# A change to a kernel

A Trainium2 kernel in raw Bass. Each change is traced through the code before it is run; then its result is given, and at the end why.

## The inputs

From the reference program:

~~~python
kernel_name = 'mk_decoder_postln_d2_seqx_r4_3f0a8c'
~~~

The reference program's inputs, by name, type and shape:

~~~text
x: float32 [8, 256, 512]
ctx_1024: float32 [8, 256, 256]
fside_BxSx2_0: float32 [8, 256, 2]
mask_BxS2_bf1: bool [8, 256]
L0_attn_Wq: float32 [2048, 512]
L0_attn_Wkv: float32 [256, 512]
L0_attn_Wkvh: float32 [32, 512]
L0_attn_Wg: float32 [32, 512]
L0_attn_Wout: float32 [512, 2048]
L0_xattn_Wq: float32 [512, 512]
L0_xattn_Wkv: float32 [256, 1024]
L0_xattn_Wout: float32 [512, 512]
L0_xattn_bout: float32 [512]
L0_ffn_gate_w: float32 [8, 512]
L0_ffn_w_up: float32 [1408, 512]
L0_ffn_w_gate: float32 [1408, 512]
L0_ffn_w_down: float32 [512, 1408]
L0_ffn_up_A: float32 [8, 16, 512]
L0_ffn_up_B: float32 [8, 1408, 16]
L0_ffn_gate_A: float32 [8, 16, 512]
L0_ffn_gate_B: float32 [8, 1408, 16]
L0_ffn_down_A: float32 [8, 16, 1408]
L0_ffn_down_B: float32 [8, 512, 16]
L1_attn_Wq: float32 [512, 512]
L1_attn_Wk: float32 [512, 128]
L1_attn_Wv: float32 [512, 128]
L1_attn_Wo: float32 [512, 512]
L1_attn_bo: float32 [512]
L1_xattn_Wq: float32 [512, 2048]
L1_xattn_Wk: float32 [256, 1024]
L1_xattn_Wv: float32 [256, 1024]
L1_xattn_Wo: float32 [2048, 512]
L1_ffn_w1: float32 [2048, 512]
L1_ffn_g1: float32 [512]
L1_ffn_w2: float32 [2048, 512]
L1_ffn_g2: float32 [512]
L1_ffn_w3: float32 [512, 2048]
L1_ffn_g3: float32 [2048]
~~~

## The kernel

This version passes the check below. Parts that the changes do not touch are left out, as marked.

~~~python
from contextlib import ExitStack
import numpy as np
import concourse.bass as bass
from concourse import mybir
F32 = mybir.dt.float32
F16 = mybir.dt.float16
BF16 = mybir.dt.bfloat16
U8 = mybir.dt.uint8
U32 = mybir.dt.uint32
ALU = mybir.AluOpType
ACT = mybir.ActivationFunctionType
X_AXIS = mybir.AxisListType.X
P = 128
B = 8
N = 256
NT = N // P
E = 512
# ... lines 18 to 73 left out
def three(pe, out, a_hi, a_lo, b_hi, b_lo, first, last):
    pe.matmul(out, a_hi, b_hi, start=first, stop=False, skip_group_check=True)
    pe.matmul(out, a_hi, b_lo, start=False, stop=False, skip_group_check=True)
    return pe.matmul(out, a_lo, b_hi, start=False, stop=last, skip_group_check=True)
def load_and_split(nc, sc, G, pieces):
# ... lines 79 to 92 left out
    with nc.Block() as block:
# ... lines 94 to 96 left out
        def _(sp):
            for i, (src, hi, lo, p, k, n) in enumerate(flat):
# ... lines 99 to 102 left out
        def _(act):
            for i, (src, hi, lo, p, k, n) in enumerate(flat):
# ... lines 105 to 107 left out
        def _(dve):
            for i, (src, hi, lo, p, k, n) in enumerate(flat):
                dve.wait_ge(hi_done, i + 1)
                dve.tensor_tensor(lo, staged(i, p, k, n), hi, ALU.subtract).then_inc(lo_done, 1)
class Lasting:
    def __init__(self, nc, stack):
        self.nc, self.stack = nc, stack
    def sem(self, name):
        return self.stack.enter_context(self.nc.semaphore(name))
class Feed:
    def __init__(self, sc, name, stage, items, thr=None, mask=None, first=None):
        self.stage, self.items, self.ring, self.thr, self.mask = stage, items, stage.shape[1], thr, mask
        self.first, self.alone = first, first.shape[1] if first is not None else 0
        self.landed = [sc.sem(f"{name}_landed{i}") for i in range(self.alone + self.ring)]
        self.high_done, self.done = sc.sem(f"{name}_high"), sc.sem(f"{name}_done")
        self.masked = sc.sem(f"{name}_masked") if mask is not None else None
        self.signed = sc.sem(f"{name}_signed") if mask is not None else None
        self.fetched = self.high_at = self.low_at = self.masks = self.signs = 0
        self.highs = [sum(k in ("split", "sign") for k, *_ in items[:i + 1]) for i in range(len(items))]
    def staged(self, i):
        src = self.items[i][1]
        p, k, n = src.shape
        if i < self.alone:
            return self.first[0:p, i, 0:k * n].rearrange("p (k n) -> p k n", k=k)
        return self.stage[0:p, (i - self.alone) % self.ring, 0:k * n].rearrange("p (k n) -> p k n", k=k)
    def arrival(self, i):
        if i < self.alone:
            return self.landed[i], 16
        turn, slot = divmod(i - self.alone, self.ring)
# ... lines 137 to 158 left out
    def low(self, dve, n):
        for i in range(self.low_at, self.low_at + n):
            kind, src, hi, lo = self.items[i]
            raw = self.staged(i)
            if kind == "sum":
                self.has_landed(dve, i)
                last = dve.tensor_reduce(lo, raw.rearrange("p k (a n) -> p (k a) n", n=256), X_AXIS, ALU.add,
# ... lines 166 to 202 left out
def x_low(dve, b, s, xT, banks):
    for n in range(NT if b < B else 0):
        after(dve, s.x_hi, b, n + 1)
        at = slice(n * P, (n + 1) * P)
        dve.tensor_tensor(xT[1][:, :, at], banks[n][:, :].rearrange("p (k t) -> p k t", k=KE), xT[0][:, :, at],
                          ALU.subtract).then_inc(s.x_lo.handle, 1)
def x_counters(sc, s):
    s.x_turned = sc.counter("x_turned", NT)
    s.x_hi = sc.counter("x_hi", NT)
    s.x_lo = sc.counter("x_lo", NT)
def add_and_norm(dve, s, b, n, y, y_ready, G, steps, scale=None):
    add_and_measure(dve, s, b, n, y, y_ready, G, steps, scale)
    normalize(dve, s, b, n, G)
def add_and_measure(dve, s, b, n, y, y_ready, G, steps, scale=None):
# ... lines 217 to 219 left out
    if scale is None:
# ... lines 221 to 241 left out
def attn0(nc, G, W):
    H, D = 16, 128
    QC = 4
    HC = H // QC
    NPB = 3
    AT_X, AT_KV, AT_GATES, AT_KVH = (-14, -14), -12, -10, -6
# ... lines 248 to 250 left out
    FIRST, LAST = AT_X[0], (B - 1) * H + NORM + 3
    with Scope(nc, "a0", G.low) as sc:
# ... lines 253 to 257 left out
        qT = [sc.sb(f"qT{i}", [P, H, N], F16) for i in range(2)]
        kT = [sc.sb(f"kT{i}", [P, H, N], F16) for i in range(2)]
        oT = qT
# ... lines 261 to 274 left out
        kvh = sc.sb("kvh", [2 * H, N], F32)
        kvh_t = sc.sb("kvh_t", [P, 2, NT, 2 * H], F32)
        prob_at = sc.at
        prob = sc.sb("prob", [P, NPB, NT, N], F32)
        sums = sc.sb("sums", [P, NPB, NT], F32)
        inv = sc.sb("inv", [P, NPB, NT], F32)
        negmax = sc.sb("negmax", [P, NPB, NT], F32)
        pT = [sc.sb(f"pT{i}", [P, 2, NT, N], F16) for i in range(2)]
        tables = Tables(nc, sc, G, W, G.c0.rope, prob_at)
        own = Feed(sc, "own", place(nc, "a0_ring", [P, 4, 1024], F32, TOP - 5 * 4096),
                   split_pieces(kt_view(W["L0_attn_WkvT"]), wkv[0], wkv[1], KE, 2 * D)
                   + split_pieces(kt_view(W["L0_attn_WhT"]), wgh[0], wgh[1], KE, 4 * H)
                   + split_pieces(kt_view(W["L0_attn_WqT"]), wq[0], wq[1], 2, E)
                   + split_pieces(kt_view(W["L0_attn_WoutT"]), wo[0], wo[1], 2, E))
# ... lines 289 to 295 stand in the diff
        s.v_hi, s.k_parts, s.k_ready = sc.sem("v_hi"), sc.sem("k_parts"), sc.sem("k_ready")
        s.g_act, s.g_copied, s.g_sum, s.g_exp = sc.sem("g_act"), sc.sem("g_copied"), sc.sem("g_sum"), sc.sem("g_exp")
        s.kvh_ready, s.kvh_t_ready = sc.sem("kvh_ready"), sc.sem("kvh_t_ready")
        s.q_parts, s.q_ready, s.kh_ready = sc.sem("q_parts"), sc.sem("q_ready"), sc.sem("kh_ready")
        s.q_hi, s.q_lo = sc.sem("q_hi"), sc.sem("q_lo")
        s.t_ready, s.t_hi, s.t_lo = sc.sem("t_ready"), sc.sem("t_hi"), sc.sem("t_lo")
        s.s_ready, s.m_ready, s.e_ready, s.i_ready = (
            sc.sem("s_ready"), sc.sem("m_ready"), sc.sem("e_ready"), sc.sem("i_ready"))
# ... lines 304 to 308 left out
        def due(t, places, shift=0):
            out = []
            for i, at in enumerate(places):
                b, rest = divmod(t - shift - at, H)
                if rest == 0 and 0 <= b < B:
                    out.append((b, i))
            return out
        def head(t, lag):
            return t - lag if 0 <= t - lag < B * H else None
        def turns(t):
            out = [("k", b, i) for b, i in due(t, AT_K)]
            if head(t, TURN_P) is not None:
                out.append(("p", *divmod(head(t, TURN_P), H)))
            return out
        def uses(t):
            return ([("x", b, i) for b, i in due(t, AT_X)] + [("kv", b, i) for b, i in due(t, (AT_KV,))]
                    + [("gates", b, i) for b, i in due(t, (AT_GATES,))] + [("kvh", b, i) for b, i in due(t, (AT_KVH,))]
                    + [("q", b, i) for b, i in due(t, AT_Q)])
        turn_no = {key: i for i, key in enumerate(k for t in range(FIRST, LAST) for k in turns(t))}
        use_order = [k for t in range(FIRST, LAST) for k in uses(t)]
        use_no = {key: i for i, key in enumerate(use_order)}
        def bank_free(no):
            kind, b, i = use_order[no]
            return {"x": (s.x_lo, NT * b + i + 1), "kv": (s.k_parts, b + 1), "gates": (s.g_copied, b + 1),
                    "kvh": (s.kvh_t_ready, b + 1), "q": (s.q_parts, 8 * b + i + 1)}[kind]
        def bank(key):
            return XB[use_no[key] % 2]
        def turn_bank(key):
            return TB[turn_no[key] % 2]
        def rows4(ap):
            return ap.rearrange("p (h d) -> p h d", h=HC)
        def heads2(ap):
            return ap.rearrange("p (h n) -> p h n", h=2)
        with nc.Block() as block:
            @block.sync
            def _(sp):
# ... lines 345 to 364 left out
            def _(pool):
                def add_q(b, j):
                    no = 8 * b + j
                    pool.wait_ge(s.q_parts, no + 1)
                    pool.tensor_tensor(q_rot[:, no % 2, :], q_cos[:, :], q_sin[:, :], ALU.add).then_inc(s.q_ready, 1)
                def low_q(b, j):
                    no = 8 * b + j
                    pool.wait_ge(s.q_hi, no + 1)
                    pool.tensor_tensor(qT[1][:, 2 * j:2 * j + 2, :], heads2(q_rot[:, no % 2, :]),
                                       qT[0][:, 2 * j:2 * j + 2, :], ALU.subtract).then_inc(s.q_lo, 1)
                def head_keys(b, j):
                    c, n = divmod(j, NT)
                    no = 8 * b + j
# ... lines 378 to 380 left out
                    if no >= 2:
                        before = divmod(no - 2, 8)
                        pool.wait_ge(s.t_ready, turn_no["k", before[0], before[1]] + 1)
                    pool.tensor_tensor(rows4(kh_rows[:, no % 2, :]),
# ... lines 385 to 387 left out
                def weigh(a):
                    r = a % NPB
                    pool.wait_ge(s.i_ready, a + 1)
                    pool.tensor_tensor(prob[:, r, 0, 0:P], prob[:, r, 0, 0:P], inv[:, r, 0:1].broadcast_to([P, P]),
                                       ALU.mult)
                    pool.tensor_tensor(prob[:, r, 1, :], prob[:, r, 1, :], inv[:, r, 1:2].broadcast_to([P, N]), ALU.mult)\
# ... lines 394 to 398 left out
                for t in range(FIRST, LAST):
                    for b, j in due(t, AT_K, -1):
                        head_keys(b, j)
                    if head(t, 1) is not None:
                        weigh(head(t, 1))
                    for b, j in due(t, AT_Q, SPLIT_Q):
                        low_q(b, j)
                    for b, j in due(t, AT_Q):
                        add_q(b, j)
                    for b, n in due(t, (NORM, NORM)):
                        rstd(b, n)
            @block.tensor
            def _(pe):
                def turn(key, blocks):
                    no = turn_no[key]
                    if no >= 2:
                        pe.wait_ge(s.t_lo, no - 1)
# ... lines 416 to 418 left out
                def turn_k(b, j):
                    no = 8 * b + j
                    pe.wait_ge(s.kh_ready, no + 1)
                    T = turn_bank(("k", b, j))
                    turn(("k", b, j), [(T[:, i * P:(i + 1) * P], kh_rows[:, no % 2, i * P:(i + 1) * P])
                                       for i in range(HC)])
                def turn_p(a):
                    key = ("p", *divmod(a, H))
                    T, pr = turn_bank(key), prob[:, a % NPB, :, :]
                    pe.wait_ge(s.p_ready, a + 1)
                    turn(key, [(T[:, 0:P], pr[:, 0, 0:P]), (T[:, P:2 * P], pr[:, 1, 0:P]),
                               (T[:, 3 * P:4 * P], pr[:, 1, P:2 * P])])
                def make_free(key):
                    no = use_no[key]
                    if no >= 2:
                        pe.wait_ge(*bank_free(no - 2))
                def turn_x(b, n):
                    key = ("x", b, n)
                    make_free(key)
                    pe.wait_ge(x_in[b], 16)
                    for k in range(KE):
                        last = pe.transpose(bank(key)[:, k * P:(k + 1) * P], G.x[:, b * NT + n, k * P:(k + 1) * P],
                                            G.ident[:, :])
                    last.then_inc(s.x_ready, 1)
                def keys_values(b):
                    key, r = ("kv", b, 0), b % 2
                    pe.wait_ge(s.x_lo, NT * (b + 1))
                    make_free(key)
                    if b == 0:
                        pe.wait_ge(own.done, 1)
                    for n in range(NT):
                        rows = slice(n * P, (n + 1) * P)
                        for k in range(KE):
                            last = three(pe, bank(key)[:, n * 2 * D:(n + 1) * 2 * D], xT[0][:, r, k, rows],
                                         xT[1][:, r, k, rows], wkv[0][:, k, :], wkv[1][:, k, :], k == 0, k == KE - 1)
                    last.then_inc(s.x_ready, 1)
                def gates(b):
                    key, r = ("gates", b, 0), b % 2
                    make_free(key)
                    if b == 0:
                        pe.wait_ge(own.done, 2)
                    for i in range(2):
                        at = slice(i * 2 * H, (i + 1) * 2 * H)
                        for k in range(KE):
                            last = three(pe, bank(key)[0:2 * H, i * N:(i + 1) * N], wgh[0][:, k, at], wgh[1][:, k, at],
                                         xT[0][:, r, k, :], xT[1][:, r, k, :], k == 0, k == KE - 1)
                    last.then_inc(s.x_ready, 1)
                def turn_kvh(b):
                    key = ("kvh", b, 0)
                    pe.wait_ge(s.kvh_ready, b + 1)
                    make_free(key)
                    for n in range(NT):
                        last = pe.transpose(bank(key)[:, n * 2 * H:(n + 1) * 2 * H], kvh[:, n * P:(n + 1) * P],
                                            G.ident[0:2 * H, 0:2 * H])
                    last.then_inc(s.x_ready, 1)
                def queries(b, j):
                    key, r = ("q", b, j), b % 2
                    make_free(key)
                    if b == 0 and j % 2 == 0:
                        pe.wait_ge(own.done, 2 + 2 * (j // 2 + 1))
                    for i in range(2):
                        cols = slice((2 * j + i) * D, (2 * j + i + 1) * D)
                        for k in range(KE):
                            last = three(pe, bank(key)[:, i * N:(i + 1) * N], wq[0][:, k, cols], wq[1][:, k, cols],
                                         xT[0][:, r, k, :], xT[1][:, r, k, :], k == 0, k == KE - 1)
# ... lines 484 to 491 stand in the diff
                    if h % 2 == 0:
# ... lines 493 to 501 stand in the diff
                    b, h = divmod(a, H)
                    if a:
                        pe.wait_ge(s.o_lo, a)
                    pe.wait_ge(s.t_lo, turn_no["p", b, h] + 1)
                    for m in range(NT):
                        cols = slice(m * P, N)
                        last = three(pe, O[:, cols], v[0][:, b % 2, m, :], v[1][:, b % 2, m, :],
                                     pT[0][:, a % 2, m, cols], pT[1][:, a % 2, m, cols], m == 0, m == NT - 1)
                    last.then_inc(s.o_ready, 1)
                def project(a):
                    b, h = divmod(a, H)
# ... lines 513 to 515 left out
                    for n in range(NT):
                        if h == 0 and b:
                            pe.wait_ge(s.y_read, NT * (b - 1) + n + 1)
                        last = three(pe, Y[n][:, :], oT[0][:, h, n * P:(n + 1) * P], oT[1][:, h, n * P:(n + 1) * P],
# ... lines 520 to 522 left out
                for t in range(FIRST, LAST):
                    if head(t, 0) is not None:
                        scores(head(t, 0))
                    for b, j in due(t, AT_K):
                        turn_k(b, j)
                    for lag in (WO + 1, WO):
                        if t % 2 == 0 and head(t, lag) is not None:
                            project(head(t, lag))
                    if head(t, TURN_P) is not None:
                        turn_p(head(t, TURN_P))
                    for b, n in due(t, AT_X):
                        turn_x(b, n)
                    for b, _ in due(t, (AT_KV,)):
                        keys_values(b)
                    for b, _ in due(t, (AT_GATES,)):
                        gates(b)
                    for b, _ in due(t, (AT_KVH,)):
                        turn_kvh(b)
                    for b, j in due(t, AT_Q):
                        queries(b, j)
                    if head(t, PV) is not None:
                        pv(head(t, PV))
            @block.scalar
            def _(act):
# ... lines 547 to 549 left out
                def hi_p(a):
                    b, h = divmod(a, H)
                    T = turn_bank(("p", b, h))
                    act.wait_ge(s.t_ready, turn_no["p", b, h] + 1)
                    if a >= 2:
                        act.wait_ge(s.o_ready, a - 1)
                    for m in range(NT):
                        last = act.mul(pT[0][:, a % 2, m, m * P:N], T[:, m * N + m * P:(m + 1) * N],
                                       kvh_t[:, b % 2, m, H + h:H + h + 1])
                    last.then_inc(s.t_hi, 1)
                def expo(a):
                    r = a % NPB
# ... lines 562 to 570 stand in the diff
                    act.copy(oT[0][:, a % H, :], O[:, 0:N]).then_inc(s.o_hi, 1)
                def made(key):
                    act.wait_ge(s.x_ready, use_no[key] + 1)
                    return bank(key)
                for t in range(FIRST, LAST):
                    for b, j in due(t, AT_K):
                        c, n = divmod(j, NT)
                        turned(("k", b, j), kT[0][:, c * HC:(c + 1) * HC, n * P:(n + 1) * P])
                    if head(t, 0) is not None:
                        expo(head(t, 0))
                    for b, _ in due(t, (AT_GATES,), 2):
                        act.wait_ge(s.g_sum, b + 1)
                        act.activation(g_fac[:, :], g_cum[:, 0:N], ACT.Exp).then_inc(s.g_exp, 1)
                    if head(t, TURN_P) is not None:
                        hi_p(head(t, TURN_P))
                    for b, j in due(t, AT_Q, SPLIT_Q):
                        no = 8 * b + j
                        act.wait_ge(s.q_ready, no + 1)
                        act.copy(qT[0][:, 2 * j:2 * j + 2, :], heads2(q_rot[:, no % 2, :])).then_inc(s.q_hi, 1)
                    for b, n in due(t, AT_X):
# ... lines 591 to 593 left out
                    for b, _ in due(t, (AT_KV,)):
                        ps = made(("kv", b, 0))[:, :].rearrange("p (n d) -> p n d", n=NT)
                        act.copy(v[0][:, b % 2, :, :], ps[:, :, D:2 * D]).then_inc(s.v_hi, 1)
                    for b, _ in due(t, (AT_GATES,)):
                        ps = made(("gates", b, 0))
# ... lines 599 to 602 left out
                        act.activation(g_abs[:, :], g_abs[:, :], ACT.Exp, scale=-1.0).then_inc(s.g_act, 1)
                        act.wait_ge(s.g_act, 3 * b + 2)
                        act.activation(g_log[:, :], g_abs[:, :], ACT.Ln, bias=1.0).then_inc(s.g_act, 1)
                    if head(t, PV) is not None:
                        hi_o(head(t, PV))
# ... lines 608 to 612 left out
            def _(dve):
                dve.memset(g_cum[:, 0:1], 0.0)
                chained = [0]
                def step(ins):
                    chained[0] += 1
                    ins.then_inc(s.chain, 1)
                    dve.wait_ge(s.chain, chained[0])
                def low(key, out_lo, out_hi):
                    dve.wait_ge(s.t_hi, turn_no[key] + 1)
                    dve.tensor_tensor(out_lo, turn_bank(key)[:, :].rearrange("p (k t) -> p k t", k=HC), out_hi,
                                      ALU.subtract).then_inc(s.t_lo, 1)
                def rowmax(a):
                    r = a % NPB
# ... lines 626 to 633 stand in the diff
                    if a >= NPB:
                        dve.wait_ge(s.p_ready, a - NPB + 1)
                    dve.reciprocal(inv[:, a % NPB, :], sums[:, a % NPB, :]).then_inc(s.i_ready, 1)
                def lo_p(a):
                    b, h = divmod(a, H)
                    T, r = turn_bank(("p", b, h)), a % 2
# ... lines 640 to 643 left out
                                                        ALU.mult, ALU.subtract)
                    last.then_inc(s.t_lo, 1)
                def lo_o(a):
                    dve.wait_ge(s.o_hi, a + 1)
                    dve.tensor_tensor(oT[1][:, a % H, :], O[:, 0:N], oT[0][:, a % H, :], ALU.subtract)\
                        .then_inc(s.o_lo, 1)
                def rotate_q(b, j):
                    key, no, half = ("q", b, j), 8 * b + j, D // 2
                    dve.wait_ge(s.x_ready, use_no[key] + 1)
                    if no:
                        dve.wait_ge(s.q_ready, no)
                    ps, cos, sin = heads2(bank(key)[:, :]), heads2(q_cos[:, :]), heads2(q_sin[:, :])
                    dve.tensor_tensor(cos, ps, rope_q[:, 0:1, :].broadcast_to([P, 2, N]), ALU.mult)
                    dve.tensor_tensor(sin[0:half], ps[half:D], rope_q[half:D, 1:2, :].broadcast_to([half, 2, N]), ALU.mult)
                    dve.tensor_tensor(sin[half:D], ps[0:half], rope_q[0:half, 1:2, :].broadcast_to([half, 2, N]), ALU.mult)\
                        .then_inc(s.q_parts, 1)
                def rotate_k(b):
                    ps = bank(("kv", b, 0))[:, :].rearrange("p (n d) -> p n d", n=NT)
# ... lines 662 to 669 left out
                    dve.tensor_tensor(k_part[:, 1, :, D // 2:D], ps[:, :, 0:D // 2], rope_k[:, 1, :, D // 2:D], ALU.mult)\
                        .then_inc(s.k_parts, 1)
                    dve.wait_ge(s.k_parts, b + 1)
# ... lines 673 to 676 left out
                def add_y(b, n):
                    dve.wait_ge(s.y_ready, NT * b + n + 1)
                    dve.tensor_tensor(G.r[:, n, :], Y[n][:, :], G.x[:, b * NT + n, :], ALU.add).then_inc(s.y_read, 1)
# ... lines 680 to 689 left out
                for t in range(FIRST, LAST):
                    if head(t, 0) is not None:
                        rowmax(head(t, 0))
                    for b, j in due(t, AT_K):
                        c, n = divmod(j, NT)
                        at = (slice(None), slice(c * HC, (c + 1) * HC), slice(n * P, (n + 1) * P))
                        low(("k", b, j), kT[1][at], kT[0][at])
                    if head(t, 1) is not None:
                        invert(head(t, 1))
                    for b, _ in due(t, (AT_GATES,), 1):
                        dve.wait_ge(s.g_act, 3 * b + 3)
                        dve.wait_ge(s.g_copied, b + 1)
# ... lines 702 to 705 left out
                    for b, _ in due(t, (AT_GATES,), 3):
                        dve.wait_ge(s.g_exp, b + 1)
                        step(dve.tensor_tensor(g_fac[:, :], g_raw[:, 0, :], g_fac[:, :], ALU.mult))
                        dve.tensor_tensor_scan(kvh[:, :], G.ones[0:2 * H, :], g_fac[:, :], 0.0, ALU.mult, ALU.add)\
                            .then_inc(s.kvh_ready, 1)
                    if head(t, TURN_P) is not None:
                        lo_p(head(t, TURN_P))
                    for b, n in due(t, (NORM - 1, NORM - 1)):
                        add_y(b, n)
                    for b, n in due(t, AT_X):
                        dve.wait_ge(s.x_hi, NT * b + n + 1)
                        at = slice(n * P, (n + 1) * P)
                        dve.tensor_tensor(xT[1][:, b % 2, :, at],
                                          bank(("x", b, n))[:, :].rearrange("p (k t) -> p k t", k=KE),
                                          xT[0][:, b % 2, :, at], ALU.subtract).then_inc(s.x_lo, 1)
                    for b, _ in due(t, (AT_KV,)):
                        rotate_k(b)
                    for b, _ in due(t, (AT_GATES,)):
                        dve.wait_ge(s.g_act, 3 * b + 1)
                        dve.tensor_copy(g_raw[:, :, :], bank(("gates", b, 0))[0:2 * H, :]
                                        .rearrange("p (i t) -> p i t", i=2)).then_inc(s.g_copied, 1)
                    for b, _ in due(t, (AT_KVH,)):
                        dve.wait_ge(s.x_ready, use_no["kvh", b, 0] + 1)
                        dve.tensor_copy(kvh_t[:, b % 2, :, :], bank(("kvh", b, 0))[:, 0:NT * 2 * H]
                                        .rearrange("p (n h) -> p n h", n=NT)).then_inc(s.kvh_t_ready, 1)
                    for b, j in due(t, AT_Q):
                        rotate_q(b, j)
                    if head(t, PV) is not None:
                        lo_o(head(t, PV))
                    if t in OWN:
                        own.low(dve, OWN[t])
# ... lines 737 to 740 left out
                    for b, n in due(t, (NORM, NORM)):
                        measure(b, n)
                    for b, n in due(t, (NORM + 1, NORM + 1)):
                        normal(b, n)
class Tables:
    TWO_PI_HI, TWO_PI_LO = 6.28125, 2 * np.pi - 6.28125
    ROUND = float(1.5 * 2 ** 23)
    def __init__(self, nc, lasting, G, W, rope, at):
# ... lines 749 to 752 left out
        self.ang, self.turns, self.trig = (place(nc, f"tab_{name}", [P, 2, B * NT, 8], F32, at + 128 + 1024 * i)
                                           for i, name in enumerate(("ang", "turns", "trig")))
# ... lines 755 to 790 left out
def small_attention(nc, G, W, tag, H, D, KVH, causal, from_ctx, bias_dram, at, w, low, fed=None):
# ... lines 792 to 795 left out
    VW = D + 1
    NG = 4
    GH = H // NG
    GB = GH // HB
    NPX, NPH = 3, 6
    NV = 2 if from_ctx else 3
    PIECES = 3 if causal else 2
    EW = 3 * P if causal else 2 * N
# ... lines 804 to 807 left out
    with Scope(nc, tag, low) as sc:
        wq, wkv, wo = w.wq, w.wkv, w.wo
        cT, rope, own = (w.cT, w.rope, w.feed) if from_ctx else (None, None, None)
        bias = sc.sb("bias", [P, E], F32)
# ... lines 812 to 819 left out
        prob = sc.sb("prob", [P, NPX, EW], F32)
# ... lines 821 to 826 left out
        SB, ST, OB, PB = G.psS, G.psT, G.psO, G.psP
# ... lines 828 to 839 left out
        kv_kinds = (("k", 0), ("k", 1), ("v", 0), ("v", 1)) if from_ctx else (("kv", 0), ("kv", 1))
# ... lines 841 to 844 left out
        def pieces_at(t):
            i, slot = divmod(t, H)
            out = []
            for kind, n in (("x", 0), ("x", 1), *kv_kinds, ("q", 0), ("q", 1)):
                b, rest = divmod(t - at[f"{kind}{n}"], H)
                if rest == 0 and 0 <= b + 1 < B:
                    out.append((kind, b + 1, n))
            for j, place in enumerate(at["sk"]):
                b, rest = divmod(t - place, H)
                if rest == 0 and 0 <= b + 1 < B:
                    out.append(("sk", b + 1, j))
            for g in range(NG):
                b, rest = divmod(t - at["peak"] - g * GH, H)
# ... lines 858 to 864 left out
        def feeds(t):
            return feed is not None and t >= 0 and t % 6 == 3 and t // 6 < len(feed.items)
        def own_pieces(t):
            return (3, 1, 1, 1, 1, 1, 1, 1)[t - FIRST] if own is not None and t - FIRST < 8 else 0
        def needs_weights(pe, kind, b):
            if own is None:
# ... lines 871 to 879 left out
        use, freed, hi_at, v_at = {}, [], {}, {}
        freed_by = {"act": 0, "dve": 0}
        for t in range(FIRST, LAST):
            for kind, b, n in pieces_at(t):
# ... lines 884 to 887 left out
                if kind in ("x", "o", "v", "kv") or (kind == "q" and not from_ctx):
# ... lines 889 to 893 left out
        def peak_head(t):
            b, h = divmod(t - at["S"], H)
            return (b + 1, h) if 0 <= b + 1 < B else None
        def pv_head(t):
            b, h = divmod(t - at["PV"], H)
# ... lines 899 to 901 left out
        def round_p(eng, copy, c):
# ... lines 903 to 905 left out
            copy(pT[0][:, c % NPH, :], prob[:, c % NPX, :]).then_inc(p_high(c)[0], 1)
        def unit(b, kind, n):
            return 4 * b + (0 if kind == "k" else 2) + n
        def last_sk(b, kind):
            return max(use["sk", b, j] for j, u in enumerate(sk_uses) if u[0] == kind)
        with nc.Block() as block:
            @block.sync
            def _(sp):
                sp.dma_start(bias[:, :], bias_dram.rearrange("(a n) -> a n", a=1).broadcast_to([P, E]))\
# ... lines 915 to 925 left out
            def _(pool):
# ... lines 927 to 946 left out
                def low_p(c):
                    pool.wait_ge(*p_high(c))
                    pool.tensor_tensor(pT[1][:, c % NPH, :], prob[:, c % NPX, :], pT[0][:, c % NPH, :], ALU.subtract)\
                        .then_inc(s.p_lo, 1)
                pool.wait_ge(s.landed, 16)
                for t in range(FIRST, LAST):
# ... lines 953 to 961 left out
                    for kind, b, n in pieces_at(t - 1):
                        if kind == "o":
                            if b:
                                pool.wait_ge(s.x_done, NT * (b - 1) + n + 1)
                            pool.tensor_tensor(G.r[:, n, :], G.x[:, b * NT + n, :], bias[:, :], ALU.add)\
# ... lines 967 to 973 left out
            def _(pe):
                def project(b, kind, n):
                    K = KE if kind == "q" or not from_ctx else KSRC
                    w = wq if kind == "q" else wkv
                    cols = {"q": slice(0, E), "k": slice(0, KW), "v": slice(KW, 2 * KW), "kv": slice(0, 2 * KW)}[kind]
                    if kind in ("q", "kv"):
# ... lines 980 to 984 left out
                    for k in range(K):
                        last = three(pe, out, a[0][:, k, rows], a[1][:, k, rows], w[0][:, k, cols], w[1][:, k, cols],
# ... lines 987 to 993 left out
                def turn_stack(b, j):
# ... lines 995 to 999 left out
                    else:
                        pe.wait_ge(*is_free("q" if kind == "q" else "kv", b, n))
                    st = q_stack[:, b % 2, n, :, :, :] if kind == "q" else k_stack[:, n, :, :, :]
                    flat = st.rearrange("p h a d -> p (h a d)")
                    bank = bank_of("sk", b, j)[:, :].bitcast(F16)
                    for i in range(nb):
                        last = pe.transpose(bank[:, i * P:(i + 1) * P], flat[:, (b0 + i) * P:(b0 + i + 1) * P],
                                            G.ident_h[:, :])
                    last.then_inc(s.bank_ready, 1)
                def turn_peaks(b, g):
                    pe.wait_ge(s.slot_done, NG * b + g + 1)
                    bank = bank_of("peak", b, g)[:, :].bitcast(F16)
                    for i in range(GB):
                        for n in range(NT):
                            flat = q_stack[:, b % 2, n, :, :, :].rearrange("p h a d -> p (h a d)")
                            last = pe.transpose(bank[:, (i * NT + n) * P:(i * NT + n + 1) * P],
# ... lines 1016 to 1023 left out
                def output(b, n):
                    pe.wait_ge(*is_free("o", b, n))
                    for k in range(KE):
                        last = three(pe, bank_of("y", b, n)[:, :], oT[0][:, k, n * P:(n + 1) * P],
# ... lines 1028 to 1032 left out
                def scores(b, h):
# ... lines 1034 to 1039 left out
                    S, first = SB[a % 2], 0
                    for n in range(NT):
                        w = (n + 1) * P if causal else N
                        last = pe.matmul(S[:, first:first + w], qS[:, b % 2, h // HB, n * P:(n + 1) * P],
                                         kS[:, b % 2, k_of(h), 0:w], start=True, stop=not causal,
                                         skip_group_check=True)
                        if causal:
                            last = pe.matmul(S[:, first + w - P:first + w], G.ident_b[:, :], G.causal[:, :],
                                             start=False, stop=True, skip_group_check=True)
                        first += w
                    last.then_inc(s.s_ready, 1)
                def scores_turned(b, h):
# ... lines 1052 to 1056 left out
                    S = ST[c % 2]
                    for m in range(NT):
                        q0 = m * P if causal else 0
                        out = S[:, m * N:m * N + N - q0]
                        last = pe.matmul(out, kS[:, b % 2, k_of(h), m * P:(m + 1) * P], qS[:, b % 2, h // HB, q0:N],
                                         start=True, stop=not causal, skip_group_check=True)
                        if causal:
                            last = pe.matmul(S[:, m * N:m * N + P], G.causal[:, :], G.ident_b[:, :],
                                             start=False, stop=True, skip_group_check=True)
                    last.then_inc(s.st_ready, 1)
                def pv(b, h):
# ... lines 1068 to 1070 left out
                    if h == 0:
                        pe.wait_ge(*is_free("v" if from_ctx else "kv", b, NT - 1))
                    if h % GH == 0 and j >= 2:
                        pe.wait_ge(s.rows_done, j - 1)
                    for n in range(NT):
                        out = OB[j % 2][:, (n * GH + h % GH) * VW:(n * GH + h % GH + 1) * VW]
                        ms = range(n + 1 if causal else NT)
# ... lines 1078 to 1121 left out
            def _(act):
                def expo(b, h):
# ... lines 1124 to 1127 left out
                    act.activation(prob[:, c % NPX, :], ST[c % 2][:, 0:EW], ACT.Exp).then_inc(s.e_done, 1)
# ... lines 1129 to 1144 left out
                for t in range(FIRST, LAST):
                    if own_pieces(t):
                        own.high(act, own_pieces(t))
                    for kind, b, n in pieces_at(t - 1):
                        rows = slice(n * P, (n + 1) * P)
                        turned_stack = kind == "sk" and frees_bank(kind, n) == "act"
                        if kind in ("x", "o", "v", "kv", "peak") or turned_stack or (kind == "q" and not from_ctx):
                            bank = bank_of(kind, b, n)
                            act.wait_ge(s.bank_ready, use[kind, b, n] + 1)
                        if kind in ("x", "o"):
                            if kind == "x" and b:
                                act.wait_ge(s.bank_ready, use["q" if from_ctx else "kv", b - 1, NT - 1] + 1)
# ... lines 1157 to 1162 left out
                        elif kind == "v":
                            value(b, n, bank[:, 0:KW]).then_inc(s.hi_done, 1)
                        elif kind == "kv":
                            k_stack_is_free(b)
                            stack_hi(b, "k", n, bank[:, 0:KW], 1.0).then_inc(s.hi_done, 1)
                            value(b, n, bank[:, KW:2 * KW]).then_inc(s.v_done, 1)
                        elif kind == "q" and not from_ctx:
                            q_stack_is_free(b)
                            stack_hi(b, "q", n, bank[:, :], SCALE).then_inc(s.hi_done, 1)
# ... lines 1172 to 1193 left out
            def _(dve):
# ... lines 1195 to 1199 left out
                def rowmax(b, h):
                    a = b * H + h
                    dve.wait_ge(s.s_ready, a + 1)
                    S = SB[a % 2][:, 0:EW].rearrange("p (r m) -> p r m", r=PIECES)
                    dve.tensor_reduce(peak[:, h, :], S, X_AXIS, ALU.max).then_inc(s.m_done, 1)
# ... lines 1205 to 1235 left out
                def low(b, kind, n):
                    bank = bank_of(kind, b, n)
# ... lines 1238 to 1256 left out
                def rows_of(b, g):
                    j = NG * b + g
                    dve.wait_ge(s.pv_done, b * H + (g + 1) * GH)
                    O = OB[j % 2][:, 0:NT * GH * VW].rearrange("p (n h d) -> p n h d", n=NT, h=GH)
                    if j:
                        dve.wait_ge(s.rows_done, j)
                    dve.reciprocal(inv[:, :, :], O[:, :, :, D]).then_inc(s.inv_ready, 1)
# ... lines 1264 to 1331 left out
def ffn0(nc, G, W):
# ... lines 1333 to 1337 left out
    with Scope(nc, "f0", G.f0.end) as sc:
# ... lines 1339 to 1372 left out
        Z, Y = G.psO[1], G.psT
# ... lines 1374 to 1689 left out
def xattn1(nc, G, W):
    H, KVH, D = 16, 8, 128
    NS, NPB = 2, 3
    SCALE = float(1.0 / np.sqrt(np.float32(D)))
    with Scope(nc, "c1", G.low, G.c1_at) as sc:
# ... lines 1695 to 1699 left out
        qT = pair("qT", [P, H, N])
# ... lines 1701 to 1705 left out
        negmax = sc.sb("negmax", [P, NPB, NT], F32)
# ... lines 1707 to 1717 left out
        prob = up.sb("prob", [P, NPB, NT, N], F32)
# ... lines 1719 to 1747 left out
        s.e_ready = sc.counter("e_ready", H)
# ... lines 1749 to 1758 left out
        SB, Y = G.psS, G.psP
        PR = [G.psO[0], G.psO[1], G.psP[0], G.psP[1]]
        with nc.Block() as block:
# ... lines 1762 to 1794 left out
            def _(pe):
# ... lines 1796 to 1801 left out
                for b in range(B):
# ... lines 1803 to 1836 left out
                    def scores(h):
                        if h >= NS:
                            after(pe, s.m_ready, b, h - NS + 1)
                        S, hk = SB[h % NS], h // 2
# ... lines 1841 to 1883 left out
            def _(act):
                x_high(act, 0, s, xT, G.psS)
                for b in range(B):
# ... lines 1887 to 1904 left out
                    if b == B - 1:
                        act.wait_ge(w_step, 5)
                        act.activation(logs[:, 0, :], s_mean[:, :], ACT.Ln, bias=1.0)
                        act.activation(logs[:, 1, :], s_mean[:, :], ACT.Ln, bias=1.0, scale=-1.0).then_inc(logs_done, 1)
                    def expo(h):
                        after(act, s.m_ready, b, h + 1)
                        r = h % NPB
                        for n in range(NT):
                            last = act.activation(prob[:, r, n, :], prob[:, r, n, :], ACT.Exp, scale=-1.0,
                                                  bias=negmax[:, r, n:n + 1], accum_out=sums[:, r, n:n + 1])
                        last.then_inc(s.e_ready.handle, 1)
# ... lines 1916 to 1921 left out
                    def hi_o(h):
                        after(act, s.o_ready, b, h + 1)
                        act.copy(oT[0][:, h, :], G.psO[h % 2][:, 0:N]).then_inc(s.o_hi.handle, 1)
# ... lines 1925 to 1935 left out
            def _(dve):
# ... lines 1937 to 1947 left out
                for b in range(B):
# ... lines 1949 to 1984 left out
                    def invert(h):
# ... lines 1986 to 1988 left out
                        dve.reciprocal(inv[:, h % NPB, :], sums[:, h % NPB, :]).then_inc(s.i_ready.handle, 1)
# ... lines 1990 to 2026 left out
def ffn1(nc, G, W):
# ... lines 2028 to 2032 left out
    with Scope(nc, "f1", G.low, G.c1_at) as sc:
# ... lines 2034 to 2060 left out
        XT, HT, Y = G.psT[0], [G.psT[1], G.psO[0]], G.psO[1]
# ... lines 2062 to 2073 left out
        with nc.Block() as block:
# ... lines 2075 to 2130 left out
            def _(pe):
                def turn_x(t):
                    if 0 <= t < T:
# ... lines 2134 to 2136 left out
                        bank = XT[:, :].bitcast(F16)
# ... lines 2138 to 2153 left out
                def turn_h(t, g):
                    if 0 <= t < T:
# ... lines 2156 to 2158 left out
                        bank = HT[g][:, :].bitcast(F16)
# ... lines 2160 to 2185 left out
            def _(act):
# ... lines 2187 to 2200 left out
                def round_x(t):
                    if 0 <= t < T:
# ... lines 2203 to 2205 left out
                        for i in range(2):
                            last = act.activation(xg[:, t % 2, i, :], xg[:, t % 2, i, :], ACT.Identity,
                                                  bias=magic[:, 0:1], scale=qx[:, t % 2, i:i + 1])
# ... lines 2209 to 2229 left out
                def round_h(t):
                    if 0 <= t < T:
# ... lines 2232 to 2234 left out
                        for g in range(2):
                            at = slice(g * HID // 2, (g + 1) * HID // 2)
                            rounding(act.activation(hg[:, t % 2, at], hg[:, t % 2, at], ACT.Identity,
                                                    bias=magic[:, 0:1], scale=hs[:, t % 4, 6:7]))
# ... lines 2239 to 2398 left out
def plan_f0(nc, G, W, lasting, first_at, first):
# ... lines 2400 to 2447 left out
    f0.feed = Feed(lasting, "f0_own", place(nc, "f0_ring", [P, 5, 1024], F32, G.a1_at), items,
                   first=place(nc, "f0_first", [P, first, 1024], F32, first_at))
def plan(nc, G):
    G.low = -(-nc.sbuf_base // 32) * 32
    sizes = (("wq", [P, KE, E]), ("wkv", [P, KE, 2 * P]), ("wo", [P, KE, E]))
    G.a1_at = TOP - sum(2 * span(shape, F16) for _, shape in sizes)
    a1 = Scope(nc, "a1", G.a1_at)
    G.a1 = Names()
    G.a1.wq, G.a1.wkv, G.a1.wo = ([a1.sb(f"{name}{i}", shape, F16) for i in range(2)] for name, shape in sizes)
    sizes = (("wq", [P, KE, 2048]), ("wk", [P, KC, 1024]), ("wv", [P, KC, 1024]), ("cT", [P, KC, B * N]))
    G.c1_at = G.a1_at - sum(2 * span(shape, F16) for _, shape in sizes)
    c1 = Scope(nc, "c1", G.c1_at, G.a1_at)
    G.c1 = Names()
    G.c1.wq, G.c1.wk, G.c1.wv, G.c1.cT = ([c1.sb(f"{name}{i}", shape, F16) for i in range(2)] for name, shape in sizes)
    f1 = Scope(nc, "f1", G.c1_at, G.a1_at)
    G.w12 = [f1.sb(f"wq{i}", [P, KE, 2048], F16) for i in range(2)]
    G.w3 = f1.sb("wq2", [P, 16, E], F16)
    G.g12 = f1.sb("g12", [P, 2, E], F32)
    G.g3 = f1.sb("g3", [P, 4 * E], F32)
def build(nc, W, out, layers=6):
    with ExitStack() as stack:
        G = Names()
        G.STAGE, G.NSTAGE = 1024, 14
        def sb(name, shape, dt):
            return stack.enter_context(nc.sbuf_tensor(name, shape, dt))
        G.x = sb("x_all", [P, B * NT, E], F32)
        G.ident = sb("ident", [P, P], F32)
        G.ident_b = sb("ident_b", [P, P], BF16)
        G.ident_h = sb("ident_h", [P, P], F16)
        G.causal = sb("causal", [P, P], BF16)
        G.ones = sb("ones", [P, N], F32)
        G.ones_h = sb("ones_h", [P, P], F16)
        G.minus_half = sb("minus_half", [P, 1], F32)
        G.junk = sb("junk", [P, 1], F32)
        G.r = sb("ln_r", [P, NT, E], F32)
        G.stats = sb("ln_stats", [P, NT, 6], F32)
        G.mv = sb("ln_mv", [P, NT, 2], F32)
        G.ve = sb("ln_ve", [P, NT], F32)
        G.rstd = sb("ln_rstd", [P, NT], F32)
        G.c127 = sb("c127", [P, 3], F32)
        G.thr = sb("thr", [P, 6], F32)
        G.out = out.rearrange("b (n p) e -> p (b n) e", p=P)
# ... lines 2490 to 2493 left out
        bank = lambda name: stack.enter_context(nc.psum_tensor(name, [P, 512], F32))
        G.psS = [bank("psS0"), bank("psS1")]
        G.psT = [bank("psT0"), bank("psT1")]
        G.psO = [bank("psO0"), bank("psO1")]
        G.psP = [bank("psP0"), bank("psP1")]
        const_step = stack.enter_context(nc.semaphore("const_step"))
        with nc.Block() as block:
            @block.gpsimd
            def _(pool):
                pool.memset(G.ident[:, :], 0.0).then_inc(const_step, 1)
                pool.memset(G.causal[:, :], 0.0).then_inc(const_step, 1)
# ... lines 2505 to 2549 left out
~~~

## The check

Each version is built for the chip and then run in the instruction-level simulator with its race detector on. The run must end, and the outputs must be finite and agree with the reference within bounds. A version can fail by a data race, a semaphore race, a deadlock, NaN or inf, wrong values, a read of memory that it has not written, or a refusal by the build. The simulator fills memory that was never written with NaN and refuses most reads of bytes that still belong to an earlier tile.

## Change 1, to the kernel above

~~~diff
--- before.py
+++ after.py
@@ -289,7 +289,8 @@
         NWQ = 2 + 2 * QC
         OWN = dict.fromkeys(range(FIRST + 1, FIRST + 19, 2), 2)
         x_in = [sc.sem(f"x_in{b}") for b in range(B)]
-        S, O, Y = G.psS[0], G.psO[0], G.psP
+        O, Y = G.psO[0], G.psP
+        S = [[G.psO[0][:, N + i * P:N + (i + 1) * P], G.psS[0][:, i * N:(i + 1) * N]] for i in range(2)]
         TB, XB = G.psT, [G.psS[1], G.psO[1]]
         s = Names()
         s.x_ready, s.x_hi, s.x_lo = sc.sem("x_ready"), sc.sem("x_hi"), sc.sem("x_lo")
@@ -484,8 +485,8 @@
                     last.then_inc(s.x_ready, 1)
                 def scores(a):
                     b, h = divmod(a, H)
-                    if a:
-                        pe.wait_ge(s.e_ready, a)
+                    if a >= 2:
+                        pe.wait_ge(s.e_ready, a - 1)
                     if h % HC == 0:
                         c = h // HC
                         pe.wait_ge(s.t_lo, max(turn_no["k", b, NT * c + n] for n in range(NT)) + 1)
@@ -493,9 +494,10 @@
                         pe.wait_ge(s.q_lo, 8 * b + h // 2 + 1)
                     for n in range(NT):
                         w = (n + 1) * P
-                        three(pe, S[:, n * N:n * N + w], qT[0][:, h, n * P:(n + 1) * P], qT[1][:, h, n * P:(n + 1) * P],
+                        out = S[a % 2][n]
+                        three(pe, out, qT[0][:, h, n * P:(n + 1) * P], qT[1][:, h, n * P:(n + 1) * P],
                               kT[0][:, h, 0:w], kT[1][:, h, 0:w], True, False)
-                        last = pe.matmul(S[:, n * N + w - P:n * N + w], G.ident_b[:, :], G.causal[:, :],
+                        last = pe.matmul(out[:, w - P:w], G.ident_b[:, :], G.causal[:, :],
                                          start=False, stop=True, skip_group_check=True)
                     last.then_inc(s.s_ready, 1)
                 def pv(a):
@@ -562,9 +564,9 @@
                     act.wait_ge(s.m_ready, a + 1)
                     if a >= NPB:
                         act.wait_ge(s.t_ready, turn_no[("p", *divmod(a - NPB, H))] + 1)
-                    act.activation(prob[:, r, 0, 0:P], S[:, 0:P], ACT.Exp, bias=negmax[:, r, 0:1],
+                    act.activation(prob[:, r, 0, 0:P], S[a % 2][0], ACT.Exp, bias=negmax[:, r, 0:1],
                                    accum_out=sums[:, r, 0:1])
-                    act.activation(prob[:, r, 1, :], S[:, N:2 * N], ACT.Exp, bias=negmax[:, r, 1:2],
+                    act.activation(prob[:, r, 1, :], S[a % 2][1], ACT.Exp, bias=negmax[:, r, 1:2],
                                    accum_out=sums[:, r, 1:2]).then_inc(s.e_ready, 1)
                 def hi_o(a):
                     act.wait_ge(s.o_ready, a + 1)
@@ -626,8 +628,8 @@
                     dve.wait_ge(s.s_ready, a + 1)
                     if a >= NPB:
                         dve.wait_ge(s.e_ready, a - NPB + 1)
-                    dve.tensor_reduce(negmax[:, r, 0:1], S[:, 0:P], X_AXIS, ALU.max, negate=True)
-                    dve.tensor_reduce(negmax[:, r, 1:2], S[:, N:2 * N], X_AXIS, ALU.max, negate=True)\
+                    dve.tensor_reduce(negmax[:, r, 0:1], S[a % 2][0], X_AXIS, ALU.max, negate=True)
+                    dve.tensor_reduce(negmax[:, r, 1:2], S[a % 2][1], X_AXIS, ALU.max, negate=True)\
                         .then_inc(s.m_ready, 1)
                 def invert(a):
                     dve.wait_ge(s.e_ready, a + 1)
~~~

### Trace

1. The diff, hunk by hunk.
 - Setup: `S` was the bank `G.psS[0]`. It is now a 2x2 list. `S[i][0]` is 128 columns of `G.psO[0]` from N + 128i, and `S[i][1]` is 256 columns of `G.psS[0]` from 256i. `O` stays `G.psO[0]`, and `TB`, `XB` are unchanged.
 - `scores`, wait: `if a: wait e_ready >= a` becomes `if a >= 2: wait e_ready >= a - 1`.
 - `scores`, operands: output is `S[a % 2][n]`, and the mask matmul goes to `out[:, w - P:w]`.
 - `expo`: reads `S[a % 2][0]` and `S[a % 2][1]`.
 - `rowmax`: reads the same two.

2. Shapes and columns. N = 256, P = 128.
 - i = 0: psO0 columns 256:384 and psS0 columns 0:256.
 - i = 1: psO0 columns 384:512 and psS0 columns 256:512.
 - Row block n = 0 has w = 128 and mask columns 0:128; n = 1 has w = 256 and mask columns 128:256. Each fits its view exactly.
 - `O` is used as `O[:, 0:N]` by `hi_o` and `lo_o`, and as `O[:, cols]` with `cols = slice(m * P, N)` by `pv`, so columns 0:256. No bytes overlap with either score buffer.
 - A bank is 512 fp32, so nothing leaves its bank. Outputs are fp32 PSUM written by TensorE and read by VectorE and ScalarE, which is legal.

3. Byte reuse of a score buffer. Can `scores(a)` overwrite columns still being read?
 - a = 0 and a = 1 write distinct columns with no wait needed.
 - a = 2 waits `e_ready >= 1`, so `expo(0)` is complete. `expo(0)` waited `m_ready >= 1`, so `rowmax(0)` is complete too.
 - a = 64 waits `e_ready >= 63`, so `expo(62)` is complete, the last reader of slot 0.
 - a = 127 waits `e_ready >= 126`, so `expo(125)` is complete.
 The bytes are safe, by the new wait at distance two.

4. Accumulation bits. Does a `start=True` in psO0 harm another group in that bank?
 - `scores` runs n = 0 as three matmuls plus the mask, all on the psO0 view, finished before n = 1 begins in psS0.
 - `pv` starts at m == 0 on columns 0:256 and adds m = 1 on 128:256. No score matmul is issued between the two, since both are whole functions on one PE stream, where matmuls complete in program order as the Trainium skill's TensorE page states.
 - A `first_mm` clears bits and not data, so finished `O` or score values survive. Values are sound here.

5. Deadlock. The new wait asks for one count less than before at every a, and `e_ready` is still incremented once per `expo`. No wait was strengthened, and `rowmax`, `expo` keep their waits. No cycle is added.

6. Other orders that leaned on the old wait. `prob` reuse still goes through `t_ready` in `expo`, `negmax` through `e_ready` in `rowmax`, and `sums` and `inv` are handled in `invert`, none of which are altered. Rewriting `kT` happens on ACT and DVE at time t, after `expo(t-1)` and `rowmax(t)` on their own streams, each behind `s_ready`. `AT_K` is left out, so the exact spacing is not checked, but those waits did not come from the PE line that changed.

7. Bank sharing in psS0. Can PE write it while another engine reads it?
 - Take a = 1. `scores(1)` has no `e_ready` wait. `scores(0)` ends with `s_ready = 1`, which releases `rowmax(0)`: `dve.tensor_reduce(negmax[:, r, 1:2], S[a % 2][1], ...)`, reading psS0 columns 0:256 over 128 partitions.
 - PE goes on through the rest of step t = 0 to `scores(1)`, whose n = 1 matmuls write psS0 columns 256:512 over 128 partitions. Its waits concern `t_lo` only when `h % HC == 0` and `q_lo` only when `h % 2 == 0`. For h = 1 neither applies.
 - Middle, a = 65: it waits `e_ready >= 64`, so `expo(63)` is done. `rowmax(64)` and `expo(64)` may be reading psS0 columns 0:256 while PE writes 256:512.
 - Could other PE work at step 64 force `expo(64)` first? `turn_p` waits `p_ready` for an earlier head, `pv` waits `o_lo` for an earlier head. On DVE, `lo_o` of an earlier step precedes `rowmax(64)`. The printed lines give no wait tied to `expo(64)` or `rowmax(64)` before `scores(65)`.
 The old `wait_ge(s.e_ready, a)` was exactly that tie. It is gone, so the two accesses share a bank and all four quadrants without order.

8. Bank sharing in psO0, the second pair.
 - `rowmax(a)` and `expo(a)` read psO0 columns 256:512 while `scores(a+1)` writes its own 128 columns there, as in step 7.
 - `pv` writes psO0 columns 0:256. Its waits are `o_lo >= a` and `t_lo` for its own head, neither naming `rowmax` or `expo` of the current step's head. So `pv(t - PV)` may write while `expo(t)` reads psO0.
 - `hi_o` reads `O` after `expo(t)` on ACT, with `s.o_ready` satisfied. `scores(t+1)` needs only `e_ready >= t`, meaning `expo(t-1)`, so it may write psO0 while `hi_o` or `lo_o` reads it.
 Before the change psO0 had only `pv`, `hi_o` and `lo_o`, chained by `o_ready`, `o_hi` and `o_lo`.

9. Does disjoint column use excuse this? The Trainium skill's PSUM page states that a TensorE write and a ScalarE or VectorE access to one bank and quadrant at the same time collide even at disjoint columns, with wrong data and an error, and that ordering must be by bank rather than address. Here all 128 partitions are used on both sides. The check counts a PSUM bank conflict among data races.

10. Weighing. Bytes, values, bits and progress hold up. The fault is the unordered PE write against DVE and ACT access in psS0, first possible at `scores(1)` against `rowmax(0)`, and again in psO0 between scores, `pv` and the `O` copies. It depends on no data and recurs for nearly every head. The forecast is a data race reported as a bank conflict.

Verdict before the run: it fails with a data race (chance of passing: 7 in 100).

### Result

The version failed with a data race.

~~~text
PsumBankConflict: PSUM bank conflict (core 0): DVE READ(psO0) and the earlier PE WRITE(psO0) both use PSUM bank 4, partitions 0-31, and nothing orders them: the earlier instruction is PE instruction #178 and engine DVE is only synchronized with PE instructions through #170.
Prior Instruction I-1244 :  PE Matmult out=[dt.float32@psO0_set+384:[[512, 128], [1, 128]]] in=[dt.bfloat16@causal_set:[[128, 128], [1, 128]], dt.bfloat16@ident_b_set:[[128, 128], [1, 128]]] start_tensor_calc=False stop_tensor_calc=True tile_size=(128, 128) tile_position=(0, 0) 
Current Instruction I-9192 : DVE TensorReduce wait:S[a0_s_ready]>=1 out=[dt.float32@a0_negmax_160_set:[[6, 128], [1, 1]]] in=[dt.float32@psO0_set+256:[[512, 128], [1, 128]]] op=AluOpType.max axis=AxisListType.X negate=True 
  F
~~~

## Trying a fix

Step 8, first bullet: DVE I-9192 is `rowmax(0)` reading slot 0 at `psO0_set+256`, behind `a0_s_ready>=1` (PE through #170); PE I-1244, #178, is `scores(1)`'s mask at +384. Each slot needs its own bank; `XB` can surrender `psS1` if `make_free` waits at distance one.

~~~diff
--- before.py
+++ after.py
@@ -291,6 +291,6 @@
         x_in = [sc.sem(f"x_in{b}") for b in range(B)]
         O, Y = G.psO[0], G.psP
-        S = [[G.psO[0][:, N + i * P:N + (i + 1) * P], G.psS[0][:, i * N:(i + 1) * N]] for i in range(2)]
-        TB, XB = G.psT, [G.psS[1], G.psO[1]]
+        S = [[G.psS[i][:, 0:P], G.psS[i][:, N:2 * N]] for i in range(2)]
+        TB, XB = G.psT, [G.psO[1]]
         s = Names()
         s.x_ready, s.x_hi, s.x_lo = sc.sem("x_ready"), sc.sem("x_hi"), sc.sem("x_lo")
@@ -334,5 +334,5 @@
                     "kvh": (s.kvh_t_ready, b + 1), "q": (s.q_parts, 8 * b + i + 1)}[kind]
         def bank(key):
-            return XB[use_no[key] % 2]
+            return XB[use_no[key] % len(XB)]
         def turn_bank(key):
             return TB[turn_no[key] % 2]
@@ -432,6 +432,6 @@
                 def make_free(key):
                     no = use_no[key]
-                    if no >= 2:
-                        pe.wait_ge(*bank_free(no - 2))
+                    if no >= len(XB):
+                        pe.wait_ge(*bank_free(no - len(XB)))
                 def turn_x(b, n):
                     key = ("x", b, n)
~~~

`scores(a)` now returns to a bank only after `expo(a - 2)`, and `psO0` again holds only `O`. The risk moves to `XB`: `turn_x(b, 1)` waits for the DVE subtraction of `turn_x(b, 0)` in the same step. PE issues `scores`, `project` and `turn_p` before it, so the printed order gives no cycle. Left-out lines that use `S`, `XB` or the step constants remain the doubt. Chance of passing: 85 in 100.

The patched version passed the check.

The pass confirms separate score banks and a one-bank `XB`; the patch also removes the `psS0` pair of step 7. The score hunk alone was not tested, and the version was not run on a chip. The patch cures the fault and keeps the `e_ready` wait at distance two. It gives up one `XB` bank, and with it the overlap of a new `XB` use with the readers of the previous one.

## Why change 1 failed

The deciding rule is order by bank and quadrant, as the check and the Trainium skill's PSUM page have it. Before the change, `pe.wait_ge(s.e_ready, a)` kept score writes behind `expo(a - 1)`, and `psO0` held only `O`, chained by `o_ready`, `o_hi` and `o_lo`. A chip would be exposed to wrong data whenever the accesses overlap (not run).

The trace in hindsight. The forecast was right. Steps 7 to 9 decided it. Step 8 names the reported `psO0` pair, but its "read psO0 columns 256:512" is too wide: `rowmax(a)` and `expo(a)` each read only the 128 columns of their own slot there.

Step 10's "in psS0, first possible at `scores(1)`" puts the wrong bank first: n = 0 comes first on both sides, and it writes and reads `psO0`. The `psS0` pair of the same two heads is unordered too, since neither side waits between n = 0 and n = 1. Step 5's "at every a" fails at a = 0, where neither version waits. Step 6 is wrong that `sums` is handled in `invert`: no wait there guards its rewriting, which the `m_ready` wait in `expo` already orders.

Step 7's middle trip and step 10's "nearly every head" rest partly on left-out lines; the message names only the `psO0` pair of heads 0 and 1. Step 8's further pairs with `pv`, `hi_o` and `lo_o` were not reached by it. The patched version lacks them, since `psO0` again holds only `O`.

To carry over. When a change double-buffers a PSUM tile inside one bank, or moves it into the spare columns of another tile's bank, or relaxes a wait that kept two engines apart in a bank, check order for every pair of engines by bank and quadrant, not by columns.
